# A change to a kernel

A Trainium2 kernel in raw Bass for eight cores. Each change is traced through the code before it is run; then its result is given, and at the end why.

## The inputs

From the reference program:

~~~python
kernel_name = 'mk_seq_postln_d1_jaxref_2048_d365c6'
~~~

The reference program's inputs, by name, type and shape, before any split over the cores:

~~~text
L0_attn_u: float32 [4, 4096, 2048]
L0_attn_A_factors: float32 [8, 2, 2]
L0_attn_W_b_rank: float32 [2048, 64]
L0_attn_W_b_state: float32 [64, 256]
L0_attn_W_c_rank: float32 [256, 64]
L0_attn_W_c_model: float32 [64, 2048]
L0_attn_D_vec: float32 [2048]
L0_ffn_gate_w: float32 [8192, 2048]
L0_ffn_gate_b: float32 [8192]
L0_ffn_val_w: float32 [8192, 2048]
L0_ffn_val_b: float32 [8192]
L0_ffn_out_w: float32 [2048, 8192]
L0_ffn_out_b: float32 [2048]
~~~

## The kernel

This version passes the check below. Parts that the changes do not touch are left out, as marked.

~~~python
import contextlib
import numpy as np
import ml_dtypes
import concourse.bass as bass
import concourse.mybir as mybir
from concourse.bass_utils import run_bass_kernel_spmd
F32 = mybir.dt.float32
BF16 = mybir.dt.bfloat16
FP8 = mybir.dt.float8e4
BF = ml_dtypes.bfloat16
AF = mybir.ActivationFunctionType
ALU = mybir.AluOpType
AX = mybir.AxisListType
NCORE = 8
TOK = 2048
DM = 2048
HID = 8192
NT = 16
NK = 16
NH = 64
NJ = 2 * NH
NA = 28
NVA = 25
NG = 4
NP = 4
INV_D = 1.0 / DM
INV_W = 1.0 / (DM * HID)
EPS = 1e-5
MAGIC = 12582912.0
NWS = 4
NWQ = 4
NOW = 4
NHS = 3
NHQ = 20
NZ = 6
(C_EPS, C_TG, C_TGN, C_TV, C_TVN, C_TO, C_TON, C_ISV, C_TOTG, C_TOTV,
 C_TOTO, C_ISO) = range(12)
G_, V_ = 0, 1
JOBS = [(G_, i) for i in range(NA)]
# ... lines 40 to 43 left out
VORDER = [i for m, i in JOBS if m == V_]
VAL_AT = [[] for _ in range(NJ)]
for _q in range(NH):
    VAL_AT[_q * NVA // NH].append(_q)
OWS = NA
OWQ = OWS + 50
OW_AT = [[] for _ in range(NJ + 1)]
# ... lines 51 to 53 left out
C_GXI = 16
C_MH = 32
C_S2 = 48
C_SH = 64
C_T = 80
NCOL = 112
def build_program(debug=False):
    nc = bass.Bass("TRN2", target_bir_lowering=False,
                   dynamic_dma_scratch_size=4096)
    def dram_in(name, shape, dt=F32):
        return nc.dram_tensor(name, shape, dt, kind="ExternalInput").ap()
    u_h = dram_in("u", [TOK, DM])
    ut_h = dram_in("ut", [NG, NP, 128, 2048])
    gw_h = dram_in("gw", [NH, 128, DM])
    vw_h = dram_in("vw", [NH, 128, DM])
    ow_h = dram_in("ow", [NH, 128, DM])
    gb_h = dram_in("gb", [128, NH])
    vb_h = dram_in("vb", [128, NH])
    ob_h = dram_in("ob", [128, DM])
    dv_h = dram_in("dv", [128, DM])
    wbr_h = dram_in("wbr", [128, 1024])
    wbs_h = dram_in("wbs", [64, 256])
    wcr_h = dram_in("wcr", [128, 128])
    wcm_h = dram_in("wcm", [64, DM])
    a_h = dram_in("afac", [64, 32])
    idf_h = dram_in("idf", [128, 128])
    idb_h = dram_in("idb", [128, 128], BF16)
    out_h = nc.dram_tensor("out", [TOK, DM], F32, kind="ExternalOutput").ap()
    scr_kind = "ExternalOutput" if debug else "Internal"
    x1_scr = nc.dram_tensor("x1_scr", [NT, 128, DM], F32, kind=scr_kind).ap()
    sg_scr = nc.dram_tensor("sg_scr", [NA, 128, TOK], F32, kind=scr_kind).ap()
    h_scr = nc.dram_tensor("h_scr", [NH, 128, TOK], F32, kind=scr_kind).ap()
    oq_scr = nc.dram_tensor("oq_scr", [4, 4, 128, 16, 512], FP8,
                            kind=scr_kind).ap()
    ctx = contextlib.ExitStack()
    def keep(name, shape, dt=F32):
        return ctx.enter_context(nc.sbuf_tensor(name, shape, dt))
    cols = keep("cols", [128, NCOL])
    idf = keep("idf_s", [128, 128])
    idb = keep("idb_s", [128, 128], BF16)
    ones = keep("ones", [128, 128])
    acc_w = [keep("acc_g", [128, NH]), keep("acc_v", [128, NH])]
    acc_o = keep("acc_o", [128, NH])
    gbc = keep("gbc", [128, NH])
    vbc = keep("vbc", [128, NH])
    a_bc = keep("a_bc", [64, 32])
    rs = keep("rs", [128, 8])
    zs = keep("zs", [128, 16])
    junk = [keep("junk%d" % i, [128, 2048], BF16) for i in range(2)]
    p12 = contextlib.ExitStack()
    def shared(name, shape, dt=F32):
        return p12.enter_context(nc.sbuf_tensor(name, shape, dt))
    X = shared("X", [128, NK, TOK], BF16)
    srow = shared("srow", [128, TOK])
    wst = [shared("wst%d" % i, [128, DM]) for i in range(NWS)]
    ph1 = contextlib.ExitStack()
    def first(name, shape, dt=F32):
        return ph1.enter_context(nc.sbuf_tensor(name, shape, dt))
    utb = [first("utb%d" % i, [128, 2048]) for i in range(NP)]
    ub = [first("ub%d" % i, [128, DM]) for i in range(3)]
    x1b = [first("x1b%d" % i, [128, DM]) for i in range(2)]
    xq = [first("xq%d" % i, [128, DM], BF16) for i in range(2)]
    dp1 = first("dp1", [128, DM])
    wcm = first("wcm_s", [64, DM])
    wbr = first("wbr_s", [128, 1024])
    gbx = [first("gbx%d" % i, [128, 128]) for i in range(2)]
    t1b = first("t1b", [64, 512])
    t2b = t1b
    gmat = first("gmat", [64, 64])
    ph1.close()
    ph2 = contextlib.ExitStack()
    def second(name, shape, dt=F32):
        return ph2.enter_context(nc.sbuf_tensor(name, shape, dt))
    wq = [second("wq%d" % i, [128, NK, 128], BF16) for i in range(NWQ)]
    sgnb = [second("sgnb%d" % i, [128, 2048], BF16) for i in range(2)]
    oqb = [second("oqb%d" % i, [128, 4, 2, 512], FP8) for i in range(2)]
    sg = [second("sg%d" % i, [128, TOK]) for i in range(2)]
    hb = [second("hb%d" % i, [128, TOK]) for i in range(2)]
    hmax = second("hmax", [128, TOK])
# ... lines 133 to 136 left out
    def third(name, shape, dt=F32):
        return ctx.enter_context(nc.sbuf_tensor(name, shape, dt))
# ... lines 139 to 149 left out
    btT = x1b[0][:, 1024:1152]
    wcr = x1b[0][:, 1152:1280]
    pA = ctx.enter_context(nc.psum_tensor("pA", [128, 2048], F32))
    pB = ctx.enter_context(nc.psum_tensor("pB", [128, 2048], F32))
    pset = [pA, pB]
    p_t1 = pB[:, 0:512]
    p_t2 = pB[:, 512:1024]
    p_y = pA
    p_tr = pB[:, 1024:2048].bitcast(BF16)
    def sem(name):
        return ctx.enter_context(nc.semaphore(name))
    def sems(name, n):
        return [sem("%s%d" % (name, i)) for i in range(n)]
    d_setup = sem("d_setup")
    d_ut = sems("d_ut", NP)
    d_u = sems("d_u", 3)
    d_w = sems("d_w", NWS)
    d_os = sems("d_os", 2)
    d_vs = sems("d_vs", 4)
    d_sg = sem("d_sg")
    st_sg = sems("st_sg", 2)
    d_ow = sems("d_ow", NOW)
    d_hs = sems("d_hs", NHS)
    d_x1 = sems("d_x1", NZ)
    d_ob = sem("d_ob")
    st_x1 = sems("st_x1", 2)
# ... lines 176 to 181 left out
    v_g = sem("v_g")
    v_t1 = sem("v_t1")
    v_t2 = sem("v_t2")
    v_sum = sem("v_sum")
    v_y = sem("v_y")
    v_x1 = sem("v_x1")
    v_xq = sem("v_xq")
    v_xt = sem("v_xt")
    v_srow = sem("v_srow")
    v_totg = sem("v_totg")
    v_thg = sem("v_thg")
# ... lines 193 to 206 left out
    v_z = sem("v_z")
    v_mean = sem("v_mean")
    v_out = sem("v_out")
    a_rs = sem("a_rs")
    a_abs = sem("a_abs")
    a_vabs = sem("a_vabs")
    a_wq = sem("a_wq")
    a_silu = sem("a_silu")
    a_oa = sem("a_oa")
    a_oq = sem("a_oq")
    a_zs = sem("a_zs")
    g_dp1 = sem("g_dp1")
    g_ud = sem("g_ud")
    g_x1 = sem("g_x1")
    p_btt = sem("p_btt")
    p_g = sem("p_g")
    p_t1s = sem("p_t1s")
    p_t2s = sem("p_t2s")
    p_ys = sem("p_ys")
    p_xt = sem("p_xt")
    p_totg = sem("p_totg")
    p_totv = sem("p_totv")
# ... lines 229 to 233 left out
    def col(i, n=1):
        return cols[:, i:i + n]
    def w_src(j):
        return (gw_h if JOBS[j][0] == G_ else vw_h)[JOBS[j][1], :, :]
    def slot_count(i, n):
        return 16 * (i // n + 1)
    NPA = NH
    def sp(e):
        e.dma_start(a_bc[:, :], a_h[:, :]).then_inc(d_setup, 16)
        e.dma_start(wbs, wbs_h[:, :]).then_inc(d_setup, 16)
        e.dma_start(wcr, wcr_h[:, :]).then_inc(d_setup, 16)
        e.dma_start(idf[:, :], idf_h[:, :]).then_inc(d_setup, 16)
        e.dma_start(wbr[:, :], wbr_h[:, :]).then_inc(d_setup, 16)
        e.dma_start(dp1[:, :], dv_h[:, :]).then_inc(d_setup, 16)
        e.dma_start(wcm[:, :], wcm_h[:, :]).then_inc(d_setup, 16)
        e.dma_start(idb[:, :], idb_h[:, :]).then_inc(d_setup, 16)
        e.dma_start(gbc[:, :], gb_h[:, :]).then_inc(d_setup, 16)
        e.dma_start(vbc[:, :], vb_h[:, :]).then_inc(d_setup, 16)
        def load_ut(b):
            for q in range(NP):
                if b >= 1:
                    e.wait_ge(p_t1s, b)
                e.dma_start(utb[q][:, :], ut_h[b, q, :, :]
                            ).then_inc(d_ut[q], 16)
        def load_u(s):
            if s >= 3:
                e.wait_ge(v_xq, s - 2)
            e.dma_start(ub[s % 3][:, :], u_h[s * 128:(s + 1) * 128, :]
                        ).then_inc(d_u[s % 3], 16)
        def store_x1(s):
            e.wait_ge(v_x1, s + 1)
            e.dma_start(x1_scr[s, :, :], x1b[s % 2][:, :]
                        ).then_inc(st_x1[s % 2], 16)
        def load_pa(j):
            if j >= NWS:
                e.wait_ge(a_abs, j - NWS + 1)
            e.dma_start(wst[j % NWS][:, :], gw_h[j, :, :]
                        ).then_inc(d_w[j % NWS], 16)
        load_ut(0)
        load_u(0)
        load_u(1)
        per = NPA // NT
        for s in range(NT):
            for j in range(s * per, (s + 1) * per):
                load_pa(j)
                if j % per == 3 and s + 2 < NT:
                    load_u(s + 2)
            if s % 4 == 1 and s // 4 + 1 < NG:
                load_ut(s // 4 + 1)
            if s >= 1:
                store_x1(s - 1)
        def load_w(j):
            if j < NWS:
                e.wait_ge(a_abs, NPA - NWS + j + 1)
            else:
                e.wait_ge(a_wq, j - NWS + 1)
            e.dma_start(wst[j % NWS][:, :], w_src(j)
                        ).then_inc(d_w[j % NWS], 16)
        def load_os(n):
            if n >= 2:
                if n - 2 < NH:
                    e.wait_ge(a_oa, n - 1)
                else:
                    e.wait_ge(a_oq, n - 2 - NH + 1)
            e.dma_start(os_[n % 2][:, :], ow_h[n % NH, :, :]
                        ).then_inc(d_os[n % 2], 16)
        def store_oq(b):
            e.wait_ge(v_oq, 2 * b + 2)
            r = (b % 8) * 2
            e.dma_start(
                oq_scr[:, b // 8, :, r:r + 2, :].rearrange("n p k d -> p n (k d)"),
                oqb[b % 2][:, :, :, :].rearrange("p n k d -> p n (k d)")
            ).then_inc(st_oq[b % 2], 16)
        def store_h(v):
            e.wait_ge(v_h, v + 1)
            e.dma_start(h_scr[VORDER[v], :, :], hb[v % 2][:, :]
                        ).then_inc(st_h[v % 2], 16)
        def load_vs(q):
            if q >= 4:
                e.wait_ge(a_vabs, q - 3)
            elif q == 3:
                e.wait_ge(st_x1[0], 16 * (NT // 2))
            e.dma_start(vst[q % 4][:, :], vw_h[q, :, :]
                        ).then_inc(d_vs[q % 4], 16)
        def store_sg(i):
            e.wait_ge(a_silu, i + 1)
            e.dma_start(sg_scr[i, :, :], sg[i % 2][:, :]
                        ).then_inc(st_sg[i % 2], 16)
        def load_sg(k):
            if k == 0:
                e.wait_ge(st_sg[0], 16 * (NA // 2))
                e.wait_ge(st_sg[1], 16 * (NA // 2))
            else:
                e.wait_ge(v_h, VORDER.index(k - 1) + 1)
            e.dma_start(sg[1][:, :], sg_scr[k, :, :]).then_inc(d_sg, 16)
        for j in range(NWS):
            load_w(j)
        e.wait_ge(g_ud, NT)
        e.wait_ge(v_y, NT)
        store_x1(NT - 1)
        e.wait_ge(v_xq, NT)
        for q in VAL_AT[0]:
            load_vs(q)
        for j in range(NWS, 7):
            load_w(j)
        oq_due, v_due = 0, 0
        for j in range(NJ):
# ... lines 341 to 363 left out
        def load_x1(g, t):
            n = 4 * g + t
            if n >= NZ:
                e.wait_ge(st_out[n % NZ], 16 * (n // NZ))
            e.dma_start(zb[n % NZ][:, :], x1_scr[n, :, :]
                        ).then_inc(d_x1[n % NZ], 16)
        def load_hs(q):
            if q >= NHS:
                e.wait_ge(v_hq, q - NHS + 1)
            g, c = q // 16, q % 16
            e.dma_start(hs[q % NHS][:, :, :],
                        h_scr[4 * c:4 * c + 4, :, g * 512:(g + 1) * 512]
                        .rearrange("k p t -> p k t")
                        ).then_inc(d_hs[q % NHS], 16)
        def load_ow(w):
            if w >= NOW:
                e.wait_ge(p_ch, 4 * (w - NOW) + 4)
            e.dma_start(owb[w % NOW][:, :, :], oq_scr[(w // 4) % 4, w % 4]
                        ).then_inc(d_ow[w % NOW], 16)
        def store_out(n):
            e.wait_ge(v_out, n + 1)
            e.dma_start(out_h[n * 128:(n + 1) * 128, :], zb[n % NZ][:, :]
                        ).then_inc(st_out[n % NZ], 16)
# ... lines 387 to 425 left out
    def pe(e):
        e.wait_ge(d_setup, 10 * 16)
        e.wait_ge(v_bfly, 1)
        e.transpose(p_t1[:, 0:64], bf0[:, 0:128], idf[0:64, 0:64])
# ... lines 430 to 434 left out
        e.matmul(p_t2[0:64, 0:64], btT[:, 64:128], wcr[:, 64:128],
                 start=False, stop=True).then_inc(p_g, 1)
        e.wait_ge(v_g, 1)
        def turn(s):
            e.wait_ge(v_xq, s + 1)
            if s >= 1:
                e.wait_ge(v_srow, s)
            for k in range(NK):
                e.transpose(p_tr[:, k * 128:(k + 1) * 128],
                                 xq[s % 2][:, k * 128:(k + 1) * 128],
                                 idb[:, :])
            e.transpose(p_t1[:, 0:128], gbx[s % 2][:, :], idf[:, :]
                        ).then_inc(p_xt, 1)
        for b in range(NG):
            if b >= 1:
                e.wait_ge(v_t1, b)
                e.wait_ge(v_srow, 4 * b - 2)
            for q in range(NP):
                e.wait_ge(d_ut[q], 16 * (b + 1))
                for k in range(4):
                    kt = q * 4 + k
                    mm = e.matmul(p_t1[0:64, :],
                                  wbr[:, kt * 64:(kt + 1) * 64],
                                  utb[q][:, k * 512:(k + 1) * 512],
                                  start=(kt == 0), stop=(kt == NK - 1))
            mm.then_inc(p_t1s, 1)
            e.wait_ge(v_t1, b + 1)
            e.matmul(p_t2[0:64, :], gmat[:, :], t1b[:, :], start=True,
                     stop=True).then_inc(p_t2s, 1)
            e.wait_ge(v_t2, b + 1)
            for t in range(4):
                s = 4 * b + t
                if s >= 1:
                    e.wait_ge(v_y, s)
                for c in range(4):
                    e.matmul(p_y[:, c * 512:(c + 1) * 512],
                             t2b[:, t * 128:(t + 1) * 128],
                             wcm[:, c * 512:(c + 1) * 512], start=True,
                             stop=True).then_inc(p_ys, 1)
                if s >= 2:
                    turn(s - 2)
        turn(NT - 2)
        turn(NT - 1)
        e.wait_ge(v_totg, 1)
        e.matmul(p_t2[:, 0:1], ones[:, :], col(C_TOTG), start=True,
                 stop=True).then_inc(p_totg, 1)
        for j in range(NJ):
            ps = pset[j % 2]
            e.wait_ge(v_wq, j + 1)
            if j == NVA:
                e.wait_ge(v_totv, 1)
                e.wait_ge(v_ev, j - 1)
                e.matmul(ps[:, 0:1], ones[:, :], col(C_TOTV), start=True,
                         stop=True).then_inc(p_totv, 1)
                e.wait_ge(v_thv, 1)
            elif j == OWQ:
                e.wait_ge(v_toto, 1)
                e.wait_ge(v_ev, j - 1)
                e.matmul(ps[:, 0:1], ones[:, :], col(C_TOTO), start=True,
                         stop=True).then_inc(p_toto, 1)
                e.wait_ge(v_tho, 1)
            elif j >= 2:
                e.wait_ge(v_ev, j - 1)
            elif j == 0:
                e.wait_ge(v_y, NT)
            else:
                e.wait_ge(v_srow, NT)
            for n in range(4):
                if j == 0:
                    e.wait_ge(v_xt, 4 * n + 4)
                for k in range(NK):
                    mm = e.matmul(ps[:, n * 512:(n + 1) * 512],
                                  wq[j % NWQ][:, k, :],
                                  X[:, k, n * 512:(n + 1) * 512],
                                  start=(k == 0), stop=(k == NK - 1))
            mm.then_inc(p_job, 1)
        e.wait_ge(v_habs, 1)
        for s in range(NT):
            mm = e.transpose(pA[:, s * 128:(s + 1) * 128],
                             hmax[:, s * 128:(s + 1) * 128], idf[:, :])
        mm.then_inc(p_mt, 1)
        e.wait_ge(v_bch, 1)
        for s in range(NT):
            mm = e.transpose(pB[:, s * 128:(s + 1) * 128],
                             sg[0][:, s * 128:(s + 1) * 128], idf[:, :])
        mm.then_inc(p_shrow, 1)
        e.wait_ge(v_shrow, 1)
        for g in range(NG):
            for n in range(4):
# ... lines 524 to 527 left out
                for c in range(16):
                    q = g * 16 + c
                    w = d * 4 + c // 4
                    if c % 4 == 0:
                        e.wait_ge(d_ow[w % NOW], slot_count(w, NOW))
                    if n == 0:
                        e.wait_ge(v_hq, q + 1)
                    for k in range(4):
                        kt = c * 4 + k
                        for t in range(4):
                            mm = e.matmul(
# ... lines 539 to 541 left out
                                start=(kt == 0), stop=(kt == NH - 1))
                    mm.then_inc(p_ch, 1)
    def dve(e):
        e.memset(col(C_EPS), float(EPS))
        e.memset(ones[:, :], 1.0)
        e.drain()
        e.engine_nop().then_inc(v_const, 1)
        e.wait_ge(d_setup, 10 * 16)
        e.tensor_copy(bf0, wbs)
        cur, nxt = bf0, bf1
        for lvl in range(8):
# ... lines 553 to 566 left out
            cur, nxt = nxt, cur
        e.drain()
        e.engine_nop().then_inc(v_bfly, 1)
        e.wait_ge(p_btt, 1)
        e.tensor_copy(btT, p_t1[:, 0:128]).then_inc(v_btt, 1)
        e.wait_ge(p_g, 1)
        e.tensor_copy(gmat[:, :], p_t2[0:64, 0:64]).then_inc(v_g, 1)
        def take_y(s):
            b, t = s // 4, s % 4
            if t == 0:
                e.wait_ge(p_t1s, b + 1)
                e.tensor_copy(t1b[:, :], p_t1[0:64, :]).then_inc(v_t1, 1)
                e.wait_ge(p_t2s, b + 1)
                e.tensor_copy(t2b[:, :], p_t2[0:64, :]).then_inc(v_t2, 1)
            e.wait_ge(g_ud, s + 1)
            for c in range(4):
                e.wait_ge(p_ys, 4 * s + c + 1)
                op = e.scalar_tensor_tensor(
                    ub[s % 3][:, c * 512:(c + 1) * 512],
                    p_y[:, c * 512:(c + 1) * 512], 1.0,
                    ub[s % 3][:, c * 512:(c + 1) * 512], ALU.mult, ALU.add,
                    accum_out=rs[:, 4 * (s % 2) + c:4 * (s % 2) + c + 1])
            op.then_inc(v_y, 1)
            e.drain()
            nm = col(C_T + s % 2)
            e.tensor_reduce(nm, rs[:, 4 * (s % 2):4 * (s % 2) + 4], AX.X,
                            ALU.add)
            e.drain()
            e.tensor_single_scalar(nm, nm, -INV_D, ALU.mult
                                   ).then_inc(v_sum, 1)
        def finish_x(s):
            nm, rc = col(C_T + s % 2), col(C_T + 6 + s % 2)
            mx, sc = col(C_T + 8), col(C_T + 9)
            xb, zt = x1b[s % 2], ub[s % 3]
            e.wait_ge(a_rs, s + 1)
            if s >= 2:
                e.wait_ge(st_x1[s % 2], 16 * (s // 2))
            e.tensor_scalar(xb[:, :], zt[:, :], nm, rc, ALU.add, ALU.mult
                            ).then_inc(v_x1, 1)
            e.drain()
            e.tensor_reduce(mx, xb[:, :], AX.X, ALU.max,
                            apply_absolute_value=True)
            e.drain()
            e.tensor_scalar(col(C_GXI + s), mx, 1e-5, 1.0 / 127.0, ALU.max,
                            ALU.mult)
            e.drain()
            e.reciprocal(sc, col(C_GXI + s))
            e.drain()
            e.tensor_scalar(zt[:, :], xb[:, :], sc, MAGIC, ALU.mult, ALU.add)
            e.drain()
            if s >= 2:
                e.wait_ge(p_xt, s - 1)
            e.tensor_single_scalar(xq[s % 2][:, :], zt[:, :], MAGIC,
                                   ALU.subtract)
            e.tensor_copy(gbx[s % 2][:, :], col(C_GXI + s)
                          .to_broadcast([128, 128])).then_inc(v_xq, 1)
        def put_xt(s):
            e.wait_ge(p_xt, s + 1)
            e.tensor_copy(X[:, :, s * 128:(s + 1) * 128],
                          p_tr.rearrange("p (k t) -> p k t", t=128)
                          ).then_inc(v_xt, 1)
            e.tensor_copy(srow[:, s * 128:(s + 1) * 128], p_t1[:, 0:128]
                          ).then_inc(v_srow, 1)
        for s in range(NT):
            take_y(s)
            if s >= 1:
                finish_x(s - 1)
            if s >= 2:
                put_xt(s - 2)
        finish_x(NT - 1)
        put_xt(NT - 2)
        put_xt(NT - 1)
        def threshold(base, total):
            e.tensor_scalar(col(base), total, INV_W, 1e-5, ALU.mult, ALU.max)
            e.drain()
            e.tensor_single_scalar(col(base + 1), col(base), -0.5, ALU.mult)
            e.tensor_single_scalar(col(base), col(base), 0.5, ALU.mult)
            e.drain()
        e.wait_ge(a_abs, NPA)
        e.tensor_reduce(col(C_TOTG), acc_w[0][:, :], AX.X, ALU.add
                        ).then_inc(v_totg, 1)
# ... lines 648 to 650 left out
        def value_sums():
            e.wait_ge(a_vabs, NH)
            e.tensor_reduce(col(C_TOTV), acc_w[1][:, :], AX.X, ALU.add
                            ).then_inc(v_totv, 1)
            e.wait_ge(p_totv, 1)
            threshold(C_TV, pset[NVA % 2][:, 0:1])
            e.engine_nop().then_inc(v_thv, 1)
            e.reciprocal(col(C_ISV), col(C_TV))
            e.drain()
            e.tensor_single_scalar(vbc[:, :], vbc[:, :], col(C_ISV), ALU.mult)
        e.wait_ge(st_x1[1], 16 * (NT // 2))
        e.wait_ge(st_x1[0], 16 * (NT // 2))
        e.memset(hmax[:, :], 0.0)
        e.memset(hmin[:, :], 0.0)
        def sum_signs(j):
            e.wait_ge(a_wq, j + 1)
            w = wq[j % NWQ][:, :, :].rearrange("p k h -> p (k h)")
            e.tensor_tensor(w, w, sgnb[j % 2][:, :], ALU.add
                            ).then_inc(v_wq, 1)
        def sum_oq(c):
            e.wait_ge(a_oq, c + 1)
            q = oqb[c // 2 % 2][:, :, c % 2, :]
            e.tensor_tensor(q, q, junk[c % 2][:, :]
                            .rearrange("p (n d) -> p n d", d=512), ALU.add,
                            saturate=False).then_inc(v_oq, 1)
        def out_w_sums():
            e.wait_ge(a_oa, NH)
            e.tensor_reduce(col(C_TOTO), acc_o[:, :], AX.X, ALU.add
                            ).then_inc(v_toto, 1)
            e.wait_ge(p_toto, 1)
            threshold(C_TO, pset[OWQ % 2][:, 0:1])
            e.engine_nop().then_inc(v_tho, 1)
# ... lines 683 to 685 left out
        for j in range(NJ):
# ... lines 687 to 699 left out
            if mat == G_:
# ... lines 701 to 703 left out
                e.tensor_tensor(sg[b][:, :], ps[:, :], srow[:, :],
                                ALU.mult).then_inc(v_ev, 1)
            else:
                h = hb[v % 2]
# ... lines 708 to 728 left out
        e.scalar_tensor_tensor(hmax[:, :], hmin[:, :], -1.0, hmax[:, :],
                               ALU.mult, ALU.max).then_inc(v_habs, 1)
        e.wait_ge(p_mt, 1)
        mh, s2, sh = col(C_MH, NT), col(C_S2, NT), col(C_SH, NT)
        e.tensor_reduce(mh, pA[:, :].rearrange("p (s t) -> p s t", t=128),
                        AX.X, ALU.max).then_inc(v_mh, 1)
        e.drain()
        e.tensor_scalar(mh, mh, col(C_TV), 1e-5, ALU.mult, ALU.max)
# ... lines 737 to 747 left out
        e.wait_ge(p_shrow, 1)
        e.tensor_copy(shrow[:, :], pB[:, :]).then_inc(v_shrow, 1)
        e.drain()
        def round_h(q):
            g = q // 16
            e.wait_ge(d_hs[q % NHS], slot_count(q, NHS))
            e.tensor_tensor(hs[q % NHS][:, :, :], hs[q % NHS][:, :, :],
                            shrow[:, g * 512:(g + 1) * 512].unsqueeze(1)
# ... lines 756 to 806 left out
    def act(e):
        def rstd(out, var):
            e.drain()
            e.activation(out, var, AF.Ln, bias=col(C_EPS), scale=INV_D)
            e.drain()
            return e.activation(out, out, AF.Exp, scale=-0.5)
        e.wait_ge(v_const, 1)
        per = NPA // NT
        for s in range(NT):
            for j in range(s * per, (s + 1) * per):
                e.wait_ge(d_w[j % NWS], slot_count(j, NWS))
                if j >= 2:
                    e.wait_ge(a_abs, j - 1)
                if s >= 1 and j == s * per:
                    e.wait_ge(a_rs, s)
                e.activation(junk[j % 2][:, :], wst[j % NWS][:, :], AF.Abs,
                             accum_out=acc_w[0][:, j:j + 1]
                             ).then_inc(a_abs, 1)
            e.wait_ge(v_sum, s + 1)
            var = col(C_T + 4 + s % 2)
            e.wait_ge(a_abs, (s + 1) * per - 1)
            e.activation(junk[0][:, :], ub[s % 3][:, :], AF.Square,
                         bias=col(C_T + s % 2), accum_out=var)
            rstd(col(C_T + 6 + s % 2), var).then_inc(a_rs, 1)
        e.wait_ge(v_thg, 1)
        def signs(j):
            th = C_TG if JOBS[j][0] == G_ else C_TV
            if JOBS[j] == (V_, NA):
                e.wait_ge(v_thv, 1)
            e.wait_ge(d_w[j % NWS], slot_count(NPA + j, NWS))
            if j >= NWQ:
                e.wait_ge(p_job, j - NWQ + 1)
            e.activation(wq[j % NWQ][:, :, :].rearrange("p k h -> p (k h)"),
                         wst[j % NWS][:, :], AF.Sign, bias=col(th))
            if j >= 2:
                e.wait_ge(v_wq, j - 1)
            e.activation(sgnb[j % 2][:, :], wst[j % NWS][:, :], AF.Sign,
                         bias=col(th + 1)).then_inc(a_wq, 1)
        def sum_ow(n):
            e.wait_ge(d_os[n % 2], slot_count(n, 2))
            if n < 2:
                e.wait_ge(a_vabs, NH)
            else:
                e.wait_ge(a_oa, n - 1)
            e.activation(junk[n % 2][:, :], os_[n % 2][:, :], AF.Abs,
                         accum_out=acc_o[:, n:n + 1]).then_inc(a_oa, 1)
        def round_ow(n):
            c = n - NH
            b = c // 2
            e.wait_ge(d_os[n % 2], slot_count(n, 2))
            if c == 0:
                e.wait_ge(v_tho, 1)
# ... lines 859 to 870 left out
        for j in range(NJ):
            if j + 3 < NJ:
                signs(j + 3)
            for q in VAL_AT[j]:
                e.wait_ge(d_vs[q % 4], slot_count(q, 4))
                if q < 2:
                    e.wait_ge(a_abs, NPA)
                    e.wait_ge(a_rs, NT)
                else:
                    e.wait_ge(a_vabs, q - 1)
# ... lines 881 to 895 left out
        for g in range(NG):
            e.wait_ge(v_mean, g + 1)
            for t in range(4):
                s = 4 * g + t
                var = col(C_T + 16 + t)
                if s < 2:
                    e.wait_ge(v_oq, NH)
                else:
                    e.wait_ge(a_zs, s - 1)
                e.activation(junk[s % 2][:, :], zb[s % NZ][:, :], AF.Square,
                             bias=col(C_T + 12 + t), accum_out=var)
                rstd(col(C_T + 20 + t), var).then_inc(a_zs, 1)
    def pool(e):
        e.wait_ge(d_setup, 10 * 16)
        e.tensor_single_scalar(dp1[:, :], dp1[:, :], 1.0, ALU.add
                               ).then_inc(g_dp1, 1)
        e.wait_ge(g_dp1, 1)
        for s in range(NT):
            e.wait_ge(d_u[s % 3], slot_count(s, 3))
            e.tensor_tensor(ub[s % 3][:, :], ub[s % 3][:, :], dp1[:, :],
                            ALU.mult).then_inc(g_ud, 1)
        e.wait_ge(d_ob, 16)
        for s in range(NT):
            e.wait_ge(d_x1[s % NZ], slot_count(s, NZ))
            e.tensor_tensor(zb[s % NZ][:, :], zb[s % NZ][:, :], obb[:, :],
                            ALU.add).then_inc(g_x1, 1)
    with nc.Block() as block:
        @block.sync
        def _(eng):
            sp(eng)
        @block.tensor
        def _(eng):
            pe(eng)
        @block.vector
        def _(eng):
            dve(eng)
        @block.scalar
        def _(eng):
            act(eng)
        @block.gpsimd
        def _(eng):
            pool(eng)
    ctx.close()
    return nc
_NC_CACHE = None
def kernel(L0_attn_u, L0_attn_A_factors, L0_attn_W_b_rank, L0_attn_W_b_state,
# ... lines 942 to 945 left out
    def f32(x):
        return np.asarray(x, dtype=np.float32)
    def c(x):
        return np.ascontiguousarray(x)
    u = c(f32(L0_attn_u).reshape(-1, DM))
    def hid_tiles(w):
        return c(w.reshape(NH, 128, NK, 128).transpose(0, 3, 2, 1)
                 .reshape(NH, 128, DM))
    shared = dict(
        gw=hid_tiles(f32(L0_ffn_gate_w)),
        vw=hid_tiles(f32(L0_ffn_val_w)),
        ow=c(f32(L0_ffn_out_w).T).reshape(NH, 128, DM),
        gb=c(f32(L0_ffn_gate_b).reshape(NH, 128).T),
        vb=c(f32(L0_ffn_val_b).reshape(NH, 128).T),
        ob=c(np.broadcast_to(f32(L0_ffn_out_b).reshape(1, DM), (128, DM))),
        dv=c(np.broadcast_to(f32(L0_attn_D_vec).reshape(1, DM), (128, DM))),
        wbr=c(f32(L0_attn_W_b_rank).reshape(16, 128, 64).transpose(1, 0, 2)
              .reshape(128, 1024)),
        wbs=c(f32(L0_attn_W_b_state)),
        wcr=c(f32(L0_attn_W_c_rank).reshape(2, 128, 64).transpose(1, 0, 2)
              .reshape(128, 128)),
        wcm=c(f32(L0_attn_W_c_model)),
        afac=c(np.broadcast_to(f32(L0_attn_A_factors).reshape(1, 32),
                               (64, 32))),
        idf=np.eye(128, dtype=np.float32),
        idb=np.eye(128, dtype=np.float32).astype(BF),
    )
    if _NC_CACHE is None:
        _NC_CACHE = build_program()
    in_maps = []
    for i in range(NCORE):
        uc = c(u[i * TOK:(i + 1) * TOK, :])
        ut = c(uc.reshape(NG, 512, NP, 4, 128).transpose(0, 2, 4, 3, 1)
               .reshape(NG, NP, 128, 2048))
        in_maps.append(dict(u=uc, ut=ut, **shared))
    res = run_bass_kernel_spmd(_NC_CACHE, in_maps, core_ids=list(range(NCORE)))
    out = np.concatenate(
        [np.asarray(r["out"], dtype=np.float32) for r in res.results], axis=0)
    return out.reshape(4, 4096, DM)
~~~

## The check

Each version is built for the chip and then run in the instruction-level simulator with its race detector on. The run must end, and the outputs must be finite and agree with the reference within bounds. A version can fail by a data race, a semaphore race, a deadlock, NaN or inf, wrong values, a read of memory that it has not written, or a refusal by the build. The simulator fills memory that was never written with NaN and refuses most reads of bytes that still belong to an earlier tile.

## Change 1, to the kernel above

~~~diff
--- before.py
+++ after.py
@@ -22,7 +22,9 @@
 NA = 28
 NVA = 25
 NG = 4
-NP = 4
+UT = 256
+NU = TOK // UT
+NAB = 3
 INV_D = 1.0 / DM
 INV_W = 1.0 / (DM * HID)
 EPS = 1e-5
@@ -62,15 +64,14 @@
                    dynamic_dma_scratch_size=4096)
     def dram_in(name, shape, dt=F32):
         return nc.dram_tensor(name, shape, dt, kind="ExternalInput").ap()
-    u_h = dram_in("u", [TOK, DM])
-    ut_h = dram_in("ut", [NG, NP, 128, 2048])
+    ut_h = dram_in("ut", [NU, 2, 128, 8 * UT])
     gw_h = dram_in("gw", [NH, 128, DM])
     vw_h = dram_in("vw", [NH, 128, DM])
     ow_h = dram_in("ow", [NH, 128, DM])
     gb_h = dram_in("gb", [128, NH])
     vb_h = dram_in("vb", [128, NH])
     ob_h = dram_in("ob", [128, DM])
-    dv_h = dram_in("dv", [128, DM])
+    dv_h = dram_in("dv", [128, NK])
     wbr_h = dram_in("wbr", [128, 1024])
     wbs_h = dram_in("wbs", [64, 256])
     wcr_h = dram_in("wcr", [128, 128])
@@ -97,7 +98,7 @@
     gbc = keep("gbc", [128, NH])
     vbc = keep("vbc", [128, NH])
     a_bc = keep("a_bc", [64, 32])
-    rs = keep("rs", [128, 8])
+    rs = keep("rs", [128, 2])
     zs = keep("zs", [128, 16])
     junk = [keep("junk%d" % i, [128, 2048], BF16) for i in range(2)]
     p12 = contextlib.ExitStack()
@@ -109,17 +110,18 @@
     ph1 = contextlib.ExitStack()
     def first(name, shape, dt=F32):
         return ph1.enter_context(nc.sbuf_tensor(name, shape, dt))
-    utb = [first("utb%d" % i, [128, 2048]) for i in range(NP)]
-    ub = [first("ub%d" % i, [128, DM]) for i in range(3)]
+    utb = [first("utb%d" % i, [128, 8, UT]) for i in range(4)]
+    ub = [first("ub%d" % i, [128, DM]) for i in range(2)]
     x1b = [first("x1b%d" % i, [128, DM]) for i in range(2)]
     xq = [first("xq%d" % i, [128, DM], BF16) for i in range(2)]
-    dp1 = first("dp1", [128, DM])
+    dgm = first("dgm", [128, NK, 128])
     wcm = first("wcm_s", [64, DM])
     wbr = first("wbr_s", [128, 1024])
     gbx = [first("gbx%d" % i, [128, 128]) for i in range(2)]
-    t1b = first("t1b", [64, 512])
-    t2b = t1b
+    t1b = [first("t1b%d" % i, [64, UT]) for i in range(2)]
+    t2b = [first("t2b%d" % i, [64, UT]) for i in range(2)]
     gmat = first("gmat", [64, 64])
+    dvc = first("dvc", [128, NK])
     ph1.close()
     ph2 = contextlib.ExitStack()
     def second(name, shape, dt=F32):
@@ -154,15 +156,15 @@
     pset = [pA, pB]
     p_t1 = pB[:, 0:512]
     p_t2 = pB[:, 512:1024]
-    p_y = pA
+    p_y_ = pA
+    p_sr = pB[:, 768:896]
     p_tr = pB[:, 1024:2048].bitcast(BF16)
     def sem(name):
         return ctx.enter_context(nc.semaphore(name))
     def sems(name, n):
         return [sem("%s%d" % (name, i)) for i in range(n)]
     d_setup = sem("d_setup")
-    d_ut = sems("d_ut", NP)
-    d_u = sems("d_u", 3)
+    d_ut = sems("d_ut", 4)
     d_w = sems("d_w", NWS)
     d_os = sems("d_os", 2)
     d_vs = sems("d_vs", 4)
@@ -183,7 +185,7 @@
     v_t1 = sem("v_t1")
     v_t2 = sem("v_t2")
     v_sum = sem("v_sum")
-    v_y = sem("v_y")
+    v_dgm = sem("v_dgm")
     v_x1 = sem("v_x1")
     v_xq = sem("v_xq")
     v_xt = sem("v_xt")
@@ -207,6 +209,7 @@
     v_z = sem("v_z")
     v_mean = sem("v_mean")
     v_out = sem("v_out")
+    a_z = sem("a_z")
     a_rs = sem("a_rs")
     a_abs = sem("a_abs")
     a_vabs = sem("a_vabs")
@@ -215,14 +218,12 @@
     a_oa = sem("a_oa")
     a_oq = sem("a_oq")
     a_zs = sem("a_zs")
-    g_dp1 = sem("g_dp1")
-    g_ud = sem("g_ud")
     g_x1 = sem("g_x1")
     p_btt = sem("p_btt")
     p_g = sem("p_g")
     p_t1s = sem("p_t1s")
     p_t2s = sem("p_t2s")
-    p_ys = sem("p_ys")
+    p_y = sem("p_y")
     p_xt = sem("p_xt")
     p_totg = sem("p_totg")
     p_totv = sem("p_totv")
@@ -243,23 +244,19 @@
         e.dma_start(wbs, wbs_h[:, :]).then_inc(d_setup, 16)
         e.dma_start(wcr, wcr_h[:, :]).then_inc(d_setup, 16)
         e.dma_start(idf[:, :], idf_h[:, :]).then_inc(d_setup, 16)
+        e.dma_start(dvc[:, :], dv_h[:, :]).then_inc(d_setup, 16)
         e.dma_start(wbr[:, :], wbr_h[:, :]).then_inc(d_setup, 16)
-        e.dma_start(dp1[:, :], dv_h[:, :]).then_inc(d_setup, 16)
         e.dma_start(wcm[:, :], wcm_h[:, :]).then_inc(d_setup, 16)
         e.dma_start(idb[:, :], idb_h[:, :]).then_inc(d_setup, 16)
         e.dma_start(gbc[:, :], gb_h[:, :]).then_inc(d_setup, 16)
         e.dma_start(vbc[:, :], vb_h[:, :]).then_inc(d_setup, 16)
         def load_ut(b):
-            for q in range(NP):
-                if b >= 1:
-                    e.wait_ge(p_t1s, b)
-                e.dma_start(utb[q][:, :], ut_h[b, q, :, :]
-                            ).then_inc(d_ut[q], 16)
-        def load_u(s):
-            if s >= 3:
-                e.wait_ge(v_xq, s - 2)
-            e.dma_start(ub[s % 3][:, :], u_h[s * 128:(s + 1) * 128, :]
-                        ).then_inc(d_u[s % 3], 16)
+            if b >= 2:
+                e.wait_ge(p_y, 2 * (b - 2) + 2)
+            for q in range(2):
+                i = b % 2 * 2 + q
+                e.dma_start(utb[i][:, :, :].rearrange("p k t -> p (k t)"),
+                            ut_h[b, q, :, :]).then_inc(d_ut[i], 16)
         def store_x1(s):
             e.wait_ge(v_x1, s + 1)
             e.dma_start(x1_scr[s, :, :], x1b[s % 2][:, :]
@@ -267,26 +264,23 @@
         def load_pa(j):
             if j >= NWS:
                 e.wait_ge(a_abs, j - NWS + 1)
-            e.dma_start(wst[j % NWS][:, :], gw_h[j, :, :]
+            e.dma_start(wst[j % NWS][:, :], gw_h[(j + NWS) % NH, :, :]
                         ).then_inc(d_w[j % NWS], 16)
         load_ut(0)
-        load_u(0)
-        load_u(1)
-        per = NPA // NT
+        load_ut(1)
         for s in range(NT):
-            for j in range(s * per, (s + 1) * per):
+            for j in range(s * NAB, (s + 1) * NAB):
                 load_pa(j)
-                if j % per == 3 and s + 2 < NT:
-                    load_u(s + 2)
-            if s % 4 == 1 and s // 4 + 1 < NG:
-                load_ut(s // 4 + 1)
+            if s % 2 == 1 and s // 2 + 2 < NU:
+                load_ut(s // 2 + 2)
             if s >= 1:
                 store_x1(s - 1)
+        for j in range(NT * NAB, NPA):
+            load_pa(j)
+            if j == NT * NAB:
+                store_x1(NT - 1)
         def load_w(j):
-            if j < NWS:
-                e.wait_ge(a_abs, NPA - NWS + j + 1)
-            else:
-                e.wait_ge(a_wq, j - NWS + 1)
+            e.wait_ge(a_wq, j - NWS + 1)
             e.dma_start(wst[j % NWS][:, :], w_src(j)
                         ).then_inc(d_w[j % NWS], 16)
         def load_os(n):
@@ -311,8 +305,6 @@
         def load_vs(q):
             if q >= 4:
                 e.wait_ge(a_vabs, q - 3)
-            elif q == 3:
-                e.wait_ge(st_x1[0], 16 * (NT // 2))
             e.dma_start(vst[q % 4][:, :], vw_h[q, :, :]
                         ).then_inc(d_vs[q % 4], 16)
         def store_sg(i):
@@ -326,12 +318,11 @@
             else:
                 e.wait_ge(v_h, VORDER.index(k - 1) + 1)
             e.dma_start(sg[1][:, :], sg_scr[k, :, :]).then_inc(d_sg, 16)
-        for j in range(NWS):
-            load_w(j)
-        e.wait_ge(g_ud, NT)
-        e.wait_ge(v_y, NT)
-        store_x1(NT - 1)
+        e.wait_ge(p_y, NT)
         e.wait_ge(v_xq, NT)
+        e.wait_ge(p_xt, NT)
+        for i in range(2):
+            e.wait_ge(st_x1[i], 16 * (NT // 2))
         for q in VAL_AT[0]:
             load_vs(q)
         for j in range(NWS, 7):
@@ -439,40 +430,64 @@
             e.wait_ge(v_xq, s + 1)
             if s >= 1:
                 e.wait_ge(v_srow, s)
+            if s % 2 == 1:
+                e.wait_ge(v_t2, min((s + 1) // 2 + 2, NU))
             for k in range(NK):
                 e.transpose(p_tr[:, k * 128:(k + 1) * 128],
                                  xq[s % 2][:, k * 128:(k + 1) * 128],
                                  idb[:, :])
-            e.transpose(p_t1[:, 0:128], gbx[s % 2][:, :], idf[:, :]
+            e.transpose(p_sr, gbx[s % 2][:, :], idf[:, :]
                         ).then_inc(p_xt, 1)
-        for b in range(NG):
+        def rank(b):
             if b >= 1:
-                e.wait_ge(v_t1, b)
-                e.wait_ge(v_srow, 4 * b - 2)
-            for q in range(NP):
-                e.wait_ge(d_ut[q], 16 * (b + 1))
-                for k in range(4):
-                    kt = q * 4 + k
-                    mm = e.matmul(p_t1[0:64, :],
-                                  wbr[:, kt * 64:(kt + 1) * 64],
-                                  utb[q][:, k * 512:(k + 1) * 512],
-                                  start=(kt == 0), stop=(kt == NK - 1))
+                e.wait_ge(v_t2, b)
+            for kt in range(NK):
+                i = b % 2 * 2 + kt // 8
+                if kt % 8 == 0:
+                    e.wait_ge(d_ut[i], 16 * (b // 2 + 1))
+                mm = e.matmul(p_t1[0:64, 0:UT],
+                              wbr[:, kt * 64:(kt + 1) * 64],
+                              utb[i][:, kt % 8, :],
+                              start=(kt == 0), stop=(kt == NK - 1))
             mm.then_inc(p_t1s, 1)
+        def state(b):
             e.wait_ge(v_t1, b + 1)
-            e.matmul(p_t2[0:64, :], gmat[:, :], t1b[:, :], start=True,
-                     stop=True).then_inc(p_t2s, 1)
-            e.wait_ge(v_t2, b + 1)
-            for t in range(4):
-                s = 4 * b + t
-                if s >= 1:
-                    e.wait_ge(v_y, s)
-                for c in range(4):
-                    e.matmul(p_y[:, c * 512:(c + 1) * 512],
-                             t2b[:, t * 128:(t + 1) * 128],
-                             wcm[:, c * 512:(c + 1) * 512], start=True,
-                             stop=True).then_inc(p_ys, 1)
-                if s >= 2:
-                    turn(s - 2)
+            if b >= 2:
+                e.wait_ge(v_srow, 2 * b - 3)
+            e.matmul(p_t2[0:64, 0:UT], gmat[:, :], t1b[b % 2][:, :],
+                     start=True, stop=True).then_inc(p_t2s, 1)
+        def model(s):
+            b, t = s // 2, s % 2
+            tok = slice(t * 128, (t + 1) * 128)
+            if t == 0:
+                e.wait_ge(v_t2, b + 1)
+            if s == 0:
+                e.wait_ge(v_dgm, 1)
+            else:
+                e.wait_ge(a_z, s)
+            for c in range(4):
+                e.matmul(p_y_[:, c * 512:(c + 1) * 512], t2b[b % 2][:, tok],
+                         wcm[:, c * 512:(c + 1) * 512], start=True,
+                         stop=False)
+                for k in range(4 * c, 4 * c + 4):
+                    mm = e.matmul(p_y_[:, k * 128:(k + 1) * 128],
+                                  utb[b % 2 * 2 + k // 8][:, k % 8, tok],
+                                  dgm[:, k, :], start=False,
+                                  stop=(k == 4 * c + 3))
+            mm.then_inc(p_y, 1)
+        rank(0)
+        state(0)
+        for b in range(NU):
+            model(2 * b)
+            if b >= 1:
+                turn(2 * b - 2)
+            if b + 1 < NU:
+                rank(b + 1)
+            model(2 * b + 1)
+            if b + 1 < NU:
+                state(b + 1)
+            if b >= 1:
+                turn(2 * b - 1)
         turn(NT - 2)
         turn(NT - 1)
         e.wait_ge(v_totg, 1)
@@ -496,7 +511,7 @@
             elif j >= 2:
                 e.wait_ge(v_ev, j - 1)
             elif j == 0:
-                e.wait_ge(v_y, NT)
+                e.wait_ge(a_z, NT)
             else:
                 e.wait_ge(v_srow, NT)
             for n in range(4):
@@ -571,33 +586,22 @@
         e.tensor_copy(btT, p_t1[:, 0:128]).then_inc(v_btt, 1)
         e.wait_ge(p_g, 1)
         e.tensor_copy(gmat[:, :], p_t2[0:64, 0:64]).then_inc(v_g, 1)
-        def take_y(s):
-            b, t = s // 4, s % 4
-            if t == 0:
-                e.wait_ge(p_t1s, b + 1)
-                e.tensor_copy(t1b[:, :], p_t1[0:64, :]).then_inc(v_t1, 1)
-                e.wait_ge(p_t2s, b + 1)
-                e.tensor_copy(t2b[:, :], p_t2[0:64, :]).then_inc(v_t2, 1)
-            e.wait_ge(g_ud, s + 1)
-            for c in range(4):
-                e.wait_ge(p_ys, 4 * s + c + 1)
-                op = e.scalar_tensor_tensor(
-                    ub[s % 3][:, c * 512:(c + 1) * 512],
-                    p_y[:, c * 512:(c + 1) * 512], 1.0,
-                    ub[s % 3][:, c * 512:(c + 1) * 512], ALU.mult, ALU.add,
-                    accum_out=rs[:, 4 * (s % 2) + c:4 * (s % 2) + c + 1])
-            op.then_inc(v_y, 1)
-            e.drain()
-            nm = col(C_T + s % 2)
-            e.tensor_reduce(nm, rs[:, 4 * (s % 2):4 * (s % 2) + 4], AX.X,
-                            ALU.add)
-            e.drain()
-            e.tensor_single_scalar(nm, nm, -INV_D, ALU.mult
-                                   ).then_inc(v_sum, 1)
+        def take_t1(b):
+            e.wait_ge(p_t1s, b + 1)
+            e.tensor_copy(t1b[b % 2][:, :], p_t1[0:64, 0:UT]
+                          ).then_inc(v_t1, 1)
+        def take_t2(b):
+            e.wait_ge(p_t2s, b + 1)
+            e.tensor_copy(t2b[b % 2][:, :], p_t2[0:64, 0:UT]
+                          ).then_inc(v_t2, 1)
+        def mean_x(s):
+            e.wait_ge(a_z, s + 1)
+            e.tensor_single_scalar(col(C_T + s % 2), rs[:, s % 2:s % 2 + 1],
+                                   -INV_D, ALU.mult).then_inc(v_sum, 1)
         def finish_x(s):
             nm, rc = col(C_T + s % 2), col(C_T + 6 + s % 2)
             mx, sc = col(C_T + 8), col(C_T + 9)
-            xb, zt = x1b[s % 2], ub[s % 3]
+            xb, zt = x1b[s % 2], ub[s % 2]
             e.wait_ge(a_rs, s + 1)
             if s >= 2:
                 e.wait_ge(st_x1[s % 2], 16 * (s // 2))
@@ -625,15 +629,25 @@
             e.tensor_copy(X[:, :, s * 128:(s + 1) * 128],
                           p_tr.rearrange("p (k t) -> p k t", t=128)
                           ).then_inc(v_xt, 1)
-            e.tensor_copy(srow[:, s * 128:(s + 1) * 128], p_t1[:, 0:128]
+            e.tensor_copy(srow[:, s * 128:(s + 1) * 128], p_sr
                           ).then_inc(v_srow, 1)
+        e.tensor_single_scalar(dvc[:, :], dvc[:, :], 1.0, ALU.add)
+        e.drain()
+        for k in range(NK):
+            op = e.tensor_single_scalar(dgm[:, k, :], idf[:, :],
+                                        dvc[:, k:k + 1], ALU.mult)
+        op.then_inc(v_dgm, 1)
+        take_t1(0)
+        take_t2(0)
         for s in range(NT):
-            take_y(s)
-            if s >= 1:
-                finish_x(s - 1)
+            mean_x(s)
+            if s % 2 == 0 and s // 2 + 1 < NU:
+                take_t1(s // 2 + 1)
+            if s % 2 == 1 and s // 2 + 1 < NU:
+                take_t2(s // 2 + 1)
+            finish_x(s)
             if s >= 2:
                 put_xt(s - 2)
-        finish_x(NT - 1)
         put_xt(NT - 2)
         put_xt(NT - 1)
         def threshold(base, total):
@@ -811,29 +825,37 @@
             e.drain()
             return e.activation(out, out, AF.Exp, scale=-0.5)
         e.wait_ge(v_const, 1)
-        per = NPA // NT
+        def sum_gw(j):
+            e.wait_ge(d_w[j % NWS], slot_count(j, NWS))
+            if j >= 2:
+                e.wait_ge(a_abs, j - 1)
+            e.activation(junk[j % 2][:, :], wst[j % NWS][:, :], AF.Abs,
+                         accum_out=acc_w[0][:, j:j + 1]).then_inc(a_abs, 1)
         for s in range(NT):
-            for j in range(s * per, (s + 1) * per):
-                e.wait_ge(d_w[j % NWS], slot_count(j, NWS))
-                if j >= 2:
-                    e.wait_ge(a_abs, j - 1)
-                if s >= 1 and j == s * per:
-                    e.wait_ge(a_rs, s)
-                e.activation(junk[j % 2][:, :], wst[j % NWS][:, :], AF.Abs,
-                             accum_out=acc_w[0][:, j:j + 1]
-                             ).then_inc(a_abs, 1)
+            sum_gw(NAB * s)
+            e.wait_ge(p_y, s + 1)
+            if s >= 2:
+                e.wait_ge(v_xq, s - 1)
+            e.activation(ub[s % 2][:, :], p_y_[:, :], AF.Identity,
+                         accum_out=rs[:, s % 2:s % 2 + 1]).then_inc(a_z, 1)
+            for j in range(NAB * s + 1, NAB * s + NAB):
+                sum_gw(j)
             e.wait_ge(v_sum, s + 1)
+            e.wait_ge(a_z, s + 1)
+            e.wait_ge(a_abs, NAB * s + NAB)
             var = col(C_T + 4 + s % 2)
-            e.wait_ge(a_abs, (s + 1) * per - 1)
-            e.activation(junk[0][:, :], ub[s % 3][:, :], AF.Square,
+            e.activation(junk[0][:, :], ub[s % 2][:, :], AF.Square,
                          bias=col(C_T + s % 2), accum_out=var)
             rstd(col(C_T + 6 + s % 2), var).then_inc(a_rs, 1)
+        e.wait_ge(a_rs, NT)
+        for j in range(NT * NAB, NPA):
+            sum_gw(j)
         e.wait_ge(v_thg, 1)
         def signs(j):
             th = C_TG if JOBS[j][0] == G_ else C_TV
             if JOBS[j] == (V_, NA):
                 e.wait_ge(v_thv, 1)
-            e.wait_ge(d_w[j % NWS], slot_count(NPA + j, NWS))
+            e.wait_ge(d_w[j % NWS], slot_count(NPA + j - NWS, NWS))
             if j >= NWQ:
                 e.wait_ge(p_job, j - NWQ + 1)
             e.activation(wq[j % NWQ][:, :, :].rearrange("p k h -> p (k h)"),
@@ -906,14 +928,6 @@
                              bias=col(C_T + 12 + t), accum_out=var)
                 rstd(col(C_T + 20 + t), var).then_inc(a_zs, 1)
     def pool(e):
-        e.wait_ge(d_setup, 10 * 16)
-        e.tensor_single_scalar(dp1[:, :], dp1[:, :], 1.0, ALU.add
-                               ).then_inc(g_dp1, 1)
-        e.wait_ge(g_dp1, 1)
-        for s in range(NT):
-            e.wait_ge(d_u[s % 3], slot_count(s, 3))
-            e.tensor_tensor(ub[s % 3][:, :], ub[s % 3][:, :], dp1[:, :],
-                            ALU.mult).then_inc(g_ud, 1)
         e.wait_ge(d_ob, 16)
         for s in range(NT):
             e.wait_ge(d_x1[s % NZ], slot_count(s, NZ))
@@ -958,7 +972,7 @@
         gb=c(f32(L0_ffn_gate_b).reshape(NH, 128).T),
         vb=c(f32(L0_ffn_val_b).reshape(NH, 128).T),
         ob=c(np.broadcast_to(f32(L0_ffn_out_b).reshape(1, DM), (128, DM))),
-        dv=c(np.broadcast_to(f32(L0_attn_D_vec).reshape(1, DM), (128, DM))),
+        dv=c(f32(L0_attn_D_vec).reshape(NK, 128).T),
         wbr=c(f32(L0_attn_W_b_rank).reshape(16, 128, 64).transpose(1, 0, 2)
               .reshape(128, 1024)),
         wbs=c(f32(L0_attn_W_b_state)),
@@ -975,9 +989,9 @@
     in_maps = []
     for i in range(NCORE):
         uc = c(u[i * TOK:(i + 1) * TOK, :])
-        ut = c(uc.reshape(NG, 512, NP, 4, 128).transpose(0, 2, 4, 3, 1)
-               .reshape(NG, NP, 128, 2048))
-        in_maps.append(dict(u=uc, ut=ut, **shared))
+        ut = c(uc.reshape(NU, UT, 2, 8, 128).transpose(0, 2, 4, 3, 1)
+               .reshape(NU, 2, 128, 8 * UT))
+        in_maps.append(dict(ut=ut, **shared))
     res = run_bass_kernel_spmd(_NC_CACHE, in_maps, core_ids=list(range(NCORE)))
     out = np.concatenate(
         [np.asarray(r["out"], dtype=np.float32) for r in res.results], axis=0)
~~~

### Trace

1. Hunks in order.
- Constants: NP goes; UT=256, NU=8, NAB=3 arrive.
- DRAM: `u` is dropped, `ut` becomes [8,2,128,2048], `dv` [128,16].
- SBUF: rs shrinks to two columns; utb is four [128,8,256]; ub is two; dp1 gives way to dgm; t1b and t2b are pairs; dvc is new.
- PSUM: p_y_ is pA (banks 0-3); p_sr is pB 768:896, in p_t2's bank.
- Semaphores: v_dgm, a_z and p_y are new; d_u, v_y, g_dp1, g_ud and p_ys go.
- SP: new load_ut; gate loads rotated by NWS; the first four load_w dropped; waits before load_vs changed.
- PE: rank, state, model, turn. DVE: take_t1, take_t2, mean_x, dgm build. ACT: sum_gw, Identity evacuation. Pool: first loop removed. Host: dv and ut packing.

2. Setup. The DMAs on d_setup are a_bc, wbs, wcr, idf, dvc, wbr, wcm, idb, gbc, vbc: ten, matching `10 * 16`. DVE waits on it before touching dvc and idf. dvc is incremented in place, then `e.drain()` precedes its use as a pointer scalar. dgm[:,k,:] = idf times dvc[:,k], with dvc[p,k] = D[128k+p]+1 from the host `.reshape(NK, 128).T`. model(0) waits `v_dgm, 1`. No reader precedes its writer.

3. Layout. `uc.reshape(NU, UT, 2, 8, 128).transpose(0, 2, 4, 3, 1)` gives [b, half, p, k, token], and utb[i][:, kt%8, :] is feature block kt over 256 tokens. rank contracts it with wbr block kt to [64,256]; state gives [64,256]; model uses 128-token slices. Each product has the right shape, and all stay fp32.

4. Does the accumulation in model survive? Per bank c, the wcm matmul with start=True covers 512 columns on 128 partitions. The Trainium skill's PSUM page says that a first_mm matmul clears the bank's bits and sets them where it writes; later ones without it add. Four diagonal matmuls each add on 128 of those columns, with start=False. Groups sit in separate banks, one after another. The result is t2·wcm + u(1+D).

5. pA between PE and ACT: model(s) waits `a_z, s`, and Identity(s) waits `p_y, s + 1`. Model(0) has no prior owner. Gate job 0 waits `a_z, NT`. PE writes and ACT reads alternate.

6. Bank 5 is shared by p_t2 and p_sr; can PE write while DVE reads? PE order: rank0 state0 model0 rank1 model1 state1; model2 turn0 rank2 model3 state2 turn1; model4 turn2 rank3 model5 state3 turn3.
- state(2) has only turn0 before it and waits v_srow 1. state(3) has turns 0-2 and waits 3. state(7) has turns 0-10 and waits 11. All p_sr reads are over.
- turn0 follows model2, which waited v_t2 2. turn1 follows state2 and waits v_t2 min(3,8)=3. turn13 waits min(9,8)=8. All p_t2 reads are over.
- Successive turns wait `v_srow, s`. The gate total's write to p_t2 waits v_totg, which DVE issues after put_xt(15).
No overlap remains in that bank.

7. Bank 4: rank(b) waits `v_t2, b`; state(b-1) ahead of it had waited v_t1 b, so the p_t1 copy is over. rank(0) follows v_g, issued after the btT copy.

8. t1b and t2b reuse. take_t1(b+1) rewrites the buffer state(b-1) read; DVE had waited p_t2s b for take_t2(b-1). take_t2(b+1) runs at s=2b+1 after mean_x waited a_z 2b+2; ACT had waited p_y 2b+2, past every model of b-1. Both are ordered.

9. utb reuse: load_ut(b) waits `p_y, 2 * (b - 2) + 2`, both models of b-2; rank(b-2) is earlier on PE. d_ut[i] gets one DMA per use, counted 16*(b//2+1), and no second DMA flies on it before the first is consumed.

10. ub, rs and columns. Identity(s) waits `v_xq, s - 1`, so finish_x(s-2) is done with ub[s%2] and rc. rs[s%2] was read by mean_x(s-2), whose v_sum ACT waited. Square(s) waits v_sum s+1 and a_z s+1. finish_x(s) waits a_rs, which follows Square. The nm written by mean_x is read after a_rs, a semaphore chain through ACT.

11. The removed wait on a_rs before the next Abs: does sum_gw(3s+3) collide with Square's junk[0]? At s=1, sum_gw(6) writes junk[0]. Between them `rstd` begins with `e.drain()`, so Square has finished. Before Square(s), `a_abs, NAB * s + NAB` retires every Abs of the turn. After the loop `a_rs, NT` is waited. Ordered.

12. Deadlock, middle trip b=3. DVE s=6: mean_x(6) needs model6, then take_t1(4) needs rank4. PE has turn4 before it, needing v_xq 5 and v_srow 4, both from earlier DVE trips, and load_ut(4), which SP issues at s=5 after p_y 6. finish_x(6) wants p_xt 5, turn4: present. put_xt(4) follows. DVE s=7: model7 needs a_z 7; take_t2(4) needs state4, with v_t1 5 and v_srow 5 given. finish_x(7) wants p_xt 6; turn5 needs v_t2 5, just issued, and v_xq 6.
First trip: take_t1(0) and take_t2(0) precede the loop. Last: at s=15 no take remains; finish_x(15) wants p_xt 14, turn13, with v_t2 8. Then turns 14 and 15.
SP at s=6 loads jobs 18-20, waiting at most a_abs 17, met in ACT trip 5; store_x1(5) needs v_x1 6. No cycle appears.

13. Rotated gate weights. load_pa(60..63) fetches (64,..67)%64 = gate 0..3 into slots 0..3. JOBS opens with gate 0..27 on its printed line; lines 40 to 43 are left out. signs(0) waits slot_count(60,4)=256, the sixteenth load; signs(4) waits 272, matching load_w(4), which waits a_wq 1. The Abs total is a sum over all columns, so the permutation does not change it.

14. Phase-two aliasing. ph1 shrinks by about 6 KiB, so boundaries move: x1b lands under hb by the printed sizes, xq under hmax. ACT's first wq write follows v_thg (its exact lines left out, but threshold awaits the total matmul after turn15 in the printed pattern). SP's load_vs waits p_y 16 (utb, wcm, dgm, t2b read), v_xq 16 (DVE and, through a_rs, ACT), p_xt 16 (xq, gbx) and both st_x1 at 128 (x1b stores). hmax's memset also waits both st_x1 counts. Every old owner is covered wherever vst falls. Does the st_x1 wait hang SP? store_x1(15) is issued at j=48, before it.

15. Names: bf0, bf1 and wbs are bound in left-out lines; printed btT and wcr lie in x1b[0], still declared, first overwritten by finish_x(0) after v_g. Pool now begins at d_ob, whose operands are phase-three ones. Nothing printed uses a removed name.

16. No fault was found. The riskiest access is the p_sr transpose sharing bank 5 with p_t2; `e.wait_ge(v_t2, min((s + 1) // 2 + 2, NU))` and `e.wait_ge(v_srow, 2 * b - 3)` close it. The remaining risk is in unseen alias lines. The forecast is a pass.

Verdict before the run: it passes the check (chance of passing: 84 in 100).

### Result

The version passed the check.

## Why change 1 passed

A near version failed with a data race:

~~~text
PsumBankConflict: PSUM bank conflict (core 0): DVE READ(pB) and the earlier PE WRITE(pB) both use PSUM bank 5, partitions 0-31, and nothing orders them: the earlier instruction is PE instruction #169 and engine DVE is only synchronized with PE instructions through #152.
Prior Instruction I-1687 :  PE Matmult out=[dt.float32@pB_set+768:[[2048, 128], [1, 128]]] in=[dt.float32@idf_s_set:[[128, 128], [1, 128]], dt.float32@gbx1_set:[[128, 128], [1, 128]]] start_tensor_calc=True stop_tensor_calc=True is_transpose=True tile_size=(128, 128) tile_position=(0, 0)  update:S[p_xt]++1
[cut]
~~~

From that version to this one:

~~~diff
--- before.py
+++ after.py
@@ -431,4 +431,6 @@
             if s >= 1:
                 e.wait_ge(v_srow, s)
+            if s % 2 == 1:
+                e.wait_ge(v_t2, min((s + 1) // 2 + 2, NU))
             for k in range(NK):
                 e.transpose(p_tr[:, k * 128:(k + 1) * 128],
@@ -451,6 +453,6 @@
         def state(b):
             e.wait_ge(v_t1, b + 1)
-            if b >= 1:
-                e.wait_ge(v_srow, max(2 * b - 3, 0))
+            if b >= 2:
+                e.wait_ge(v_srow, 2 * b - 3)
             e.matmul(p_t2[0:64, 0:UT], gmat[:, :], t1b[b % 2][:, :],
                      start=True, stop=True).then_inc(p_t2s, 1)
~~~

The easiest place to break was PSUM bank 5. There the part of `p_t2` that `state` writes, `p_t2[0:64, 0:UT]` (pB 512:768), and the new `p_sr = pB[:, 768:896]` use disjoint columns of one bank.

PE issues `state(b + 1)` and then `turn(2 * b - 1)`, while DVE copies the state result in `take_t2`. This version's odd turns first wait `e.wait_ge(v_t2, min((s + 1) // 2 + 2, NU))`. For turn(1) that is v_t2 3, the increment of take_t2(2).

The near version lacks that wait. Its message names a PE transpose of gbx1 into pB+768 as #169, with DVE synchronized only through #152. A turn is 16 transposes plus the gbx one, so #152 is the instruction just before the turn: the state matmul whose p_t2s the copy awaited. The unordered pair is therefore a take_t2 read against the odd turn's `p_sr` write. Counting four setup instructions (partly left out), it is likely take_t2(2) against turn(1).

The other differing line changes nothing: for b=1 the old wait was v_srow 0, and for b >= 2 the values agree.

The rule is the message's: same bank and partitions, unordered. The Trainium skill's PSUM page agrees, since disjoint columns still collide. Even turns need no extra wait, because model(2b) has already waited v_t2 b+1.

The trace in hindsight. The forecast was right. Step 6 decided it: it put `p_t2` and `p_sr` in one bank and used the odd-turn v_t2 wait (3 for turn1, 8 for turn13) to close the DVE read. Step 12 showed that this wait makes no cycle: turn5 needs v_t2 5, issued by take_t2(4) before finish_x(7). Steps 13 to 15 rested partly on left-out lines (the rest of JOBS, the v_thg increment, the bf0, bf1, wbs and vst bindings). The pass settles those doubts for the simulator; the chip was not run.

To carry over. When a small PSUM output is moved into a bank that another result uses, list every engine's accesses to that bank in issue order. Check that each PE write waits for the other engine's copy out, even at disjoint columns.
